# A change to a kernel

A Trainium2 kernel in raw Bass. Each change is traced through the code before it is run; then its result is given, and at the end why.

## The inputs

From the reference program:

~~~python
kernel_name = 'mk_adaln_ffn_d2_seqx_r8_6b408c'
~~~

The reference program's inputs, by name, type and shape:

~~~text
x: float32 [8, 256, 128]
cond_1024: float32 [8, 128]
L0_cond_weight: float32 [128, 128]
L0_ffn_Wqkv: float32 [6, 128, 3072]
L0_ffn_q_scale: float32 [6, 64]
L0_ffn_k_scale: float32 [6, 64]
L0_ffn_Wo: float32 [6, 1024, 128]
L0_ffn_ln_g: float32 [6, 128]
L0_ffn_ln_b: float32 [6, 128]
L0_ffn_W1: float32 [6, 128, 682]
L0_ffn_b1: float32 [6, 682]
L0_ffn_W2: float32 [6, 341, 128]
L0_ffn_b2: float32 [6, 128]
L1_cond_weight: float32 [256, 256]
L1_cond_bias: float32 [256]
L1_ffn_weight: float32 [128, 128]
L1_ffn_bias: float32 [128]
~~~

## The kernel

This version passes the check below. Parts that the changes do not touch are left out, as marked.

~~~python
from contextlib import ExitStack
import numpy as np
import concourse.bass as bass
from concourse import mybir
ALU = mybir.AluOpType
ACT = mybir.ActivationFunctionType
AX = mybir.AxisListType
F32 = mybir.dt.float32
BF16 = mybir.dt.bfloat16
I32 = mybir.dt.int32
P = 128
B, T, D = 8, 256, 128
L = 6
HEADS, DH = 16, 64
INNER = HEADS * DH
W = 32
FF = 341
FB = [(0, 128), (128, 128), (256, 85)]
NG, GB = 2, 4
CH, NC = 64, 4
UT = GB * CH
HP = HEADS // 2
NW = T // W
CREDIT = 3
NEG = -1e30
TB = 32
MAGIC = float(1.5 * 2 ** 20)
def rope_tables():
# ... lines 29 to 35 left out
    scale = (base[None, :] ** power[:, None]).astype(np.float32)
    scale = np.concatenate([scale, scale], -1)
# ... lines 38 to 42 left out
    return np.ascontiguousarray(np.tile(tabs, (GB, 1, 1, 1))).astype(np.float32)
def window_masks():
# ... lines 45 to 48 left out
    return np.ascontiguousarray(np.tile(np.stack([first, usual], 1), (GB, 1, 1))).astype(np.float32)
def build(nc, xT, condT, w_cond, wq, wk, wv, scales, wo, w1, w2, smalls, w_cell, b_cell, w_out, b_out,
          tables, masks, ident, outT):
    with ExitStack() as ctx:
        def sb(name, shape, dt=F32):
            return ctx.enter_context(nc.sbuf_tensor(name, shape, dt))
        def sem(name):
            return ctx.enter_context(nc.semaphore(name))
        big = ctx.enter_context(nc.psum_tensor("big", [P, 3, 1024], F32))
        low = ctx.enter_context(nc.psum_tensor("low", [P, 2, 512], F32))
# ... lines 59 to 93 left out
        kT = [sb(f"kT{g}", [P, 3, HP, GB, W]) for g in range(NG)]
# ... lines 95 to 144 left out
        k_kept = [sem(f"k_kept{g}") for g in range(NG)]
# ... lines 146 to 167 left out
        N_LOADS = 14
        UNITS = [(l, c, g) for l in range(L) for c in range(NC) for g in range(NG)]
        N = len(UNITS)
        def after(n):
            return n + 1 + CREDIT
        def stages(i):
            return [u if 0 <= u < N else None for u in (i, i - 1, i - 2, i - 3)]
# ... lines 175 to 178 left out
        def parts(u, tokens, shifted):
            _, c, g = UNITS[u]
            w = 2 * c
            for rows, now, then, last in ((slice(0, 64), slice(0, W), slice(0, W), 0),
                                          (slice(64, P), slice(0, W - 1), slice(1, W), 0),
                                          (slice(64, P), slice(W - 1, W), slice(0, 1), 1)):
                yield (rows, [by[rows, :, :, now] for by in tokens],
                       [by[rows, g, w + last:w + last + 2, :, then] for by in shifted])
        block = ctx.enter_context(nc.Block())
        @block.sync
        def _(sp):
            for dst, src in ((xf[:], xT), (cnd[:, 0, :], condT), (wc_s[:], w_cond), (base_tab[:], tables),
# ... lines 191 to 195 left out
                             (sc_s[:].rearrange("p l k d -> p (l k d)"),
                              scales.rearrange("l k d -> (l k d)").partition_broadcast(P))):
                sp.dma_start(dst, src).then_inc(loaded, 16)
            def load_part(l, k, name):
                sp.dma_start(wqkv_s[:, INNER * k:INNER * (k + 1)], (wq, wk, wv)[k][l]).then_inc(s_w[name], 16)
            def load_wo(l):
                sp.dma_start(wo_s[:].rearrange("p k n -> p (k n)"), wo[l]).then_inc(s_w["wo"], 16)
            def load_w1(l):
                sp.dma_start(w1_s[:], w1[l]).then_inc(s_w["w1"], 16)
            def load_w2(l):
                sp.dma_start(w2_s[:].rearrange("p k n -> p (k n)"), w2[l]).then_inc(s_w["w2"], 16)
            load_part(0, 1, "K")
            load_part(0, 0, "Q")
# ... lines 209 to 211 left out
            load_w2(0)
            def more(u):
                return u is not None and u + 1 < N and UNITS[u + 1][0] != UNITS[u][0]
            for i in range(N + 3):
                a, b, t, z = stages(i)
                if more(z):
                    sp.wait_ge(s["mm_Y"], after(z))
                    load_wo(UNITS[z + 1][0])
                if t is not None:
                    sp.wait_ge(s["mm_O1"], after(t))
                    sp.dma_start(v[UNITS[t][2]][:, 0, :], v[UNITS[t][2]][:, 2, :]).then_inc(v_kept[UNITS[t][2]], 16)
                if b is not None:
                    sp.wait_ge(s["mm_S1"], after(b))
                    sp.dma_start(kT[UNITS[b][2]][:, 0], kT[UNITS[b][2]][:, 2]).then_inc(k_kept[UNITS[b][2]], 16)
                if more(a):
                    sp.wait_ge(s["mm_K1"], after(a))
                    load_part(UNITS[a + 1][0], 1, "K")
                if more(z):
                    sp.wait_ge(s["mm_H2"], after(z))
                    load_w1(UNITS[z + 1][0])
                if more(b):
                    sp.wait_ge(s["mm_V0"], after(b))
                    load_part(UNITS[b + 1][0], 2, "V")
                if more(z):
                    sp.wait_ge(s["mm_Z"], after(z))
                    load_w2(UNITS[z + 1][0])
                if more(a):
                    sp.wait_ge(s["mm_Q1"], after(a))
                    load_part(UNITS[a + 1][0], 0, "Q")
            sp.sem_inc(stored, 16)
            with sp.Fori(0, NC) as k:
                sp.wait_ge(fin_ready, k + 1)
                sp.dma_start(outT[:, bass.ds(k * (CH * B), CH * B)], fin[:]).then_inc(stored, 16)
            sp.wait_ge(stored, 16 * (NC + 1))
        @block.gpsimd
        def _(pool):
# ... lines 248 to 264 left out
            for g in range(NG):
                pool.sem_inc(k_kept[g], 16)
                pool.sem_inc(v_kept[g], 16)
            def add(name, u):
                buf = "KQ".index(name[0])
                pool.wait_ge(s["rope_" + name], after(u))
                pool.tensor_tensor(rot[:, buf, :], rot[:, buf, :], rot2[:, buf, :],
                                   ALU.add).then_inc(s["add_" + name], 1)
            def newton(name, u):
                t = ORDER.index(name)
                pool.wait_ge(s["over_" + name], after(u))
                pool.tensor_tensor(ssf[:, t, :], over[:, t, :], floor[:], ALU.add).then_inc(s["n0_" + name], 1)
                pool.wait_ge(s["ex_" + name], after(u))
                pool.tensor_tensor(rr[:, t, :], r0[:, t, :], r0[:, t, :], ALU.mult).then_inc(s["n1_" + name], 1)
                pool.wait_ge(s["n0_" + name], after(u))
                pool.wait_ge(s["n1_" + name], after(u))
                pool.tensor_tensor(rr[:, t, :], rr[:, t, :], ssf[:, t, :], ALU.mult).then_inc(s["n2_" + name], 1)
                pool.wait_ge(s["n2_" + name], after(u))
                pool.tensor_tensor(rr[:, t, :], three_halves[:], rr[:, t, :], ALU.subtract).then_inc(s["n3_" + name], 1)
                pool.wait_ge(s["n3_" + name], after(u))
                pool.tensor_tensor(rn[:, t, :], rr[:, t, :], r0[:, t, :], ALU.mult).then_inc(s["norm_" + name], 1)
            def scale(name, u):
                t, buf = ORDER.index(name), "KQ".index(name[0])
                pool.wait_ge(s["norm_" + name], after(u))
                pool.wait_ge(s["add_" + name], after(u))
                pool.tensor_tensor(kv_order(rot[:, buf, :]), kv_order(rot[:, buf, :]),
                                   rn[:, t, :].unsqueeze(2).broadcast_to([P, HEADS, DH]),
                                   ALU.mult).then_inc(s["scaled_" + name], 1)
            def normalise(w, u):
                pool.wait_ge(s[f"rec{w}"], after(u))
                pool.tensor_tensor(prob[:, w], prob[:, w],
                                   rs[:, w, :].unsqueeze(2).broadcast_to([P, HEADS, 2 * W]),
                                   ALU.mult).then_inc(s[f"prob{w}"], 1)
            def make_tables(u):
                l, c, _ = UNITS[u]
                j = u // NG
                if u >= 2 * NG:
                    pool.wait_ge(s["rope_Q1"], after(u - NG - 1))
                    pool.wait_ge(s["rope_K1"], after(u - NG - 1))
                for k in range(2):
                    pool.tensor_tensor(
                        tab[:, j % 2, 2 * k:2 * k + 2], base_tab[:, 2 * k:2 * k + 2, 2 * c:2 * c + 2],
                        sc_s[:, l, k, :].unsqueeze(1).unsqueeze(1).broadcast_to([P, 2, 2, DH]),
                        ALU.mult).then_inc(tables_ready, 1)
            def finish(u):
                _, c, g = UNITS[u]
                pool.wait_ge(s["x_ready"], after(u))
                of = xf[:, GB * g:GB * g + GB, CH * c:CH * c + CH].rearrange("p b (w i) -> p w b i", w=2)
                pool.wait_ge(s["norm_Q1"], after(min(u + 3, N - 1)))
                pool.wait_ge(s["prob1"], after(min(u + 2, N - 1)))
                pool.wait_ge(s["scaled_Q1"], after(min(u + 2, N - 1)))
                done = 3 * (u - (L - 1) * UPL)
                for k, (rows, (to,), (new,)) in enumerate(parts(u, [of], [x])):
                    if done + k > 0:
                        pool.wait_ge(xf_ready, done + k)
                    pool.tensor_tensor(to, to, new, ALU.add).then_inc(xf_ready, 1)
                pool.wait_ge(xf_ready, done + 3)
            pool.wait_ge(loaded, 16 * N_LOADS)
            make_tables(0)
            pool.wait_ge(ready, 2)
            for i in range(N + 3):
                a, b, t, z = stages(i)
                if b is not None:
                    scale("Q1", b)
                    normalise(0, b)
                if a is not None:
                    add("K0", a)
                    newton("K0", a)
                    scale("K0", a)
                    add("Q0", a)
                    newton("Q0", a)
                    scale("Q0", a)
                    if a % NG == NG - 1 and a + 1 < N:
                        make_tables(a + 1)
                    newton("K1", a)
                    add("K1", a)
                    scale("K1", a)
                if b is not None:
                    normalise(1, b)
                if a is not None:
                    add("Q1", a)
                    newton("Q1", a)
                if z is not None and UNITS[z][0] == L - 1:
                    finish(z)
        @block.tensor
        def _(pe):
            pe.wait_ge(dve_at, 5)
            pe.matmul(low[:, 0, 0:B], wc2[:], cnd[:, 2, :], start=True, stop=True).then_inc(pe_at, 1)
# ... lines 353 to 359 left out
            pe.matmul(big[64:P, 2, 0:B], wc_s[:, 64:P], xm[:, :, T], start=True, stop=True,
                      skip_group_check=True).then_inc(pe_at, 1)
            def project(name, slot, u):
                l, c, g = UNITS[u]
                w, k = int(name[1]), "QKV".index(name[0])
                pe.wait_ge(s_w[name[0]], 16 * (l + 1))
                for half in range(2):
                    mm = pe.matmul(big[:, slot, 512 * half:512 * half + 512],
                                   x[:, g, 2 * c + w].rearrange("p b i -> p (b i)"),
                                   wqkv_s[:, INNER * k + 512 * half:INNER * k + 512 * half + 512],
                                   start=True, stop=True)
                mm.then_inc(s["mm_" + name], 1)
            def turn(name, slot, u):
                pe.wait_ge(s["scaled_" + name], after(u))
                for hp in range(HP):
                    mm = pe.transpose(big[:, slot, 128 * hp:128 * hp + 128],
                                      rot[:, "KQ".index(name[0]), 128 * hp:128 * hp + 128], id_f[:])
                mm.then_inc(s["tr_" + name], 1)
            def scores(w, slot, part, u):
                l, c, g = UNITS[u]
                if part == 0:
                    pe.wait_ge(s[f"cp_Q{w}"], after(u))
                    pe.wait_ge(s[f"cp_K{w}"], after(u))
                    if w == 0:
                        pe.wait_ge(k_kept[g], 16 * (u // NG + 1))
                    for r in range(2):
                        pe.matmul(big[:, slot, 512 * r:512 * r + 512], id_b[:],
                                  mask[:, min(2 * c + w, 1)].rearrange("p h j -> p (h j)"),
                                  start=True, stop=False, skip_group_check=True)
                for hp in range(4 * part, 4 * part + 4):
                    for b in range(GB):
                        for r in range(2):
                            mm = pe.matmul(
                                big[32 * b:32 * b + 32, slot, 512 * r + 64 * hp:512 * r + 64 * hp + 64],
                                qT[64 * r:64 * r + 64, w, hp, b, :],
                                kT[g][64 * r:64 * r + 64, w:w + 2, hp, b, :],
                                start=False, stop=True, skip_group_check=True)
                if part == 1:
                    mm.then_inc(s[f"mm_S{w}"], 1)
            def attend(w, slot, first, part, u):
                g = UNITS[u][2]
                if first == 0 and part == 0:
                    pe.wait_ge(s[f"probT{w}"], after(u))
                    pe.wait_ge(s["cp_V0"], after(u))
                    if w == 0:
                        pe.wait_ge(v_kept[g], 16 * (u // NG + 1))
                if first == 1 and part == 0:
                    pe.wait_ge(s[f"mm_half{w}"], after(u))
                for q in range(2 * part, 2 * part + 2):
                    for half in range(2):
                        for row in range(4):
                            h = 4 * q + row
                            for b in (first, first + 2):
                                mm = pe.matmul(
                                    big[32 * row:32 * row + 32, slot, 256 * b + 64 * q:256 * b + 64 * q + 64],
                                    probT[32 * b:32 * b + 32, w, h % 2, h // 2, half, :],
                                    v[g][32 * b:32 * b + 32, w + half, DH * h:DH * h + DH],
                                    start=(half == 0), stop=(half == 1), skip_group_check=True)
                if part == 1:
                    mm.then_inc(s[f"mm_half{w}" if first == 0 else f"mm_O{w}"], 1)
            def project_out(u):
                pe.wait_ge(s_w["wo"], 16 * (UNITS[u][0] + 1))
                pe.wait_ge(s["oT0"], after(u))
                pe.wait_ge(s["oT1"], after(u))
                pe.wait_ge(s["x_ready"], after(u - 1))
                for k in range(8):
                    mm = pe.matmul(bank_y, wo_s[:, k, :],
# ... lines 427 to 429 left out
            def centre(u):
                _, c, g = UNITS[u]
                pe.wait_ge(s["x1_ready"], after(u))
                pe.wait_ge(s["hid2"], after(u - 1))
                pe.matmul(bank_xc, center_w[:], x1[:, g, 2 * c:2 * c + 2].rearrange("p w b i -> p (w b i)"),
                          start=True, stop=True, skip_group_check=True).then_inc(s["mm_xc"], 1)
            def variance(u):
                pe.wait_ge(s["xcs_ready"], after(u))
                pe.wait_ge(bias_ready, UNITS[u][0] + 1)
                pe.matmul(bank_var, spread_w[:], xcs[:], start=True, stop=True,
                          skip_group_check=True).then_inc(s["mm_var"], 1)
            def biases(u):
                l = UNITS[u][0]
                pe.wait_ge(s_w["w1"], 16 * (l + 1))
                for k, (f0, fn) in enumerate(FB):
                    for half in range(2):
                        mm = pe.matmul(bank_y[0:fn, 3 * half + k:3 * half + k + 1],
                                       w1_s[:, FF * half + f0:FF * half + f0 + fn], small_s[:, l, 1:2],
                                       start=True, stop=True, skip_group_check=True)
                mm.then_inc(mm_bias, 1)
            def widen(k, u):
                f0, fn = FB[k]
                pe.wait_ge(s_w["w1"], 16 * (UNITS[u][0] + 1))
                pe.wait_ge(s["xg_ready"], after(u))
                if k == 1:
                    pe.wait_ge(s["x1_ready"], after(u))
                    pe.wait_ge(s["lv_ready"], after(u))
                    pe.wait_ge(bias_ready, UNITS[u][0] + 1)
                if k == 2:
                    pe.wait_ge(s["hid0"], after(u))
                for half in (1, 0):
                    mm = pe.matmul(bank_h[k][0:fn, UT * half:UT * half + UT],
                                   w1_s[:, FF * half + f0:FF * half + f0 + fn], xg[:],
                                   start=(half == 1), stop=True, skip_group_check=True)
                mm.then_inc(s[f"mm_H{k}"], 1)
            def narrow(u):
                pe.wait_ge(s_w["w2"], 16 * (UNITS[u][0] + 1))
                for k, (f0, fn) in enumerate(FB):
                    pe.wait_ge(s[f"hid{k}"], after(u))
                for k, (f0, fn) in enumerate(FB):
                    mm = pe.matmul(bank_y, w2_s[0:fn, k, :], hh[0:fn, k, :],
                                   start=(k == 0), stop=(k == 2), skip_group_check=True)
                mm.then_inc(s["mm_Z"], 1)
            def starts(u):
                return u is not None and (u == 0 or UNITS[u - 1][0] != UNITS[u][0])
            pe.wait_ge(ready, 2)
            for i in range(N + 3):
                a, b, t, z = stages(i)
                if z is not None:
                    project_out(z)
                if b is not None:
                    pe.wait_ge(s["sq_Q1"], after(b))
                    pe.wait_ge(s["rope_Q1"], after(b))
                    scores(0, 2, 0, b)
                    scores(0, 2, 1, b)
                if t is not None:
                    attend(0, 0, 0, 0, t)
                    attend(0, 0, 0, 1, t)
                if z is not None:
                    centre(z)
                    if starts(z):
                        biases(z)
                if b is not None:
                    pe.wait_ge(s["cp_Q0"], after(b))
                    turn("K1", 1, b)
                if t is not None:
                    attend(0, 0, 1, 0, t)
                    attend(0, 0, 1, 1, t)
                if z is not None:
                    variance(z)
                if a is not None:
                    if a >= UPL:
                        pe.wait_ge(s["x_ready"], after(a - UPL))
                    pe.wait_ge(s["sub0"], after(a - 1))
                    project("K0", 2, a)
                    pe.wait_ge(s["cp_K1"], after(a - 1))
                    project("Q0", 1, a)
                if t is not None:
                    pe.wait_ge(s["oT0"], after(t))
                    attend(1, 0, 0, 0, t)
                    attend(1, 0, 0, 1, t)
                    attend(1, 0, 1, 0, t)
                    attend(1, 0, 1, 1, t)
                if b is not None:
                    if a is not None:
                        pe.wait_ge(s["sq_K0"], after(a))
                        pe.wait_ge(s["rope_K0"], after(a))
                    else:
                        pe.wait_ge(s["sub0"], after(b))
                    turn("Q1", 2, b)
                if z is not None:
                    widen(1, z)
                    widen(0, z)
                if b is not None:
                    pe.wait_ge(s["cp_Q1"], after(b))
                    scores(1, 2, 0, b)
                    scores(1, 2, 1, b)
                    pe.wait_ge(s["oT1"], after(b - 1))
                    project("V1", 0, b)
                if a is not None:
                    pe.wait_ge(s["sq_Q0"], after(a))
                    pe.wait_ge(s["rope_Q0"], after(a))
                    project("K1", 1, a)
                if z is not None:
                    widen(2, z)
                if a is not None:
                    pe.wait_ge(s["sub1"], after(a - 1))
                    turn("K0", 2, a)
                if b is not None:
                    pe.wait_ge(s["cp_V1"], after(b))
                    project("V0", 0, b)
                if z is not None:
                    narrow(z)
                if a is not None:
                    pe.wait_ge(s["cp_K0"], after(a))
                    project("Q1", 2, a)
                    pe.wait_ge(s["sq_K1"], after(a))
                    pe.wait_ge(s["rope_K1"], after(a))
                    turn("Q0", 1, a)
            def input_part(k, blk, half):
                out = big[:, 0, 512 * blk:512 * blk + 512].rearrange("p (t q b) -> p t q b", q=2, b=B)[:, :, half, :]
                pe.matmul(out, cellb[:, D * half:D * half + D], ones[:].rearrange("p (t b) -> p t b", b=B),
                          start=(half == 0), stop=False, skip_group_check=True)
                pe.matmul(out, cellx[:, D * half:D * half + D],
                          xf[:, :, bass.ds(k * CH + TB * blk, TB)].rearrange("p b t -> p t b"),
                          start=False, stop=False, skip_group_check=True)
# ... lines 556 to 619 left out
        def _(act):
            def load_set(number):
                act.add_instruction(mybir.InstLoadActFuncSet(name=nc.get_next_instruction_name(),
                                                             act_func_set_id=number))
# ... lines 624 to 629 left out
            act.activation(cnd[:, 4, :], cnd[:, 3, :], ACT.Exp, scale=-0.5).then_inc(act_at, 1)
            def squares(name, slot, u):
                last = name[0] + ("1" if name[1] == "0" else "0")
                act.wait_ge(s["mm_" + name], after(u))
                act.wait_ge(s["ss_" + last], after(u - 1 if name[1] == "0" else u))
                act.activation(sq[:, "KQ".index(name[0]), :], big[:, slot, :],
                               ACT.Square).then_inc(s["sq_" + name], 1)
            def norms(name, u):
                t = ORDER.index(name)
                act.wait_ge(s["ss_" + name], after(u))
                act.activation(over[:, t, :], ss[:, t, :], ACT.Relu, bias=consts[:, 3:4]).then_inc(s["over_" + name], 1)
                act.wait_ge(s["over_" + name], after(u))
                act.activation(lg[:, t, :], over[:, t, :], ACT.Ln, bias=consts[:, 4:5],
                               scale=float(2 ** 20)).then_inc(s["ln_" + name], 1)
                act.wait_ge(s["ln_" + name], after(u))
                act.activation(r0[:, t, :], lg[:, t, :], ACT.Exp, bias=consts[:, 0:1],
                               scale=-0.5).then_inc(s["ex_" + name], 1)
            def keep_q(w, slot, u):
                act.wait_ge(s[f"tr_Q{w}"], after(u))
                act.wait_ge(s[f"mm_S{w}"], after(u - 1))
                act.activation(qT[:, w].rearrange("p h b i -> p (h b i)"), big[:, slot, :],
                               ACT.Copy).then_inc(s[f"cp_Q{w}"], 1)
            def keep_k(w, slot, u):
                g = UNITS[u][2]
                act.wait_ge(s[f"tr_K{w}"], after(u))
                act.wait_ge(s["mm_S1"], after(u - NG))
                if w == 1:
                    act.wait_ge(k_kept[g], 16 * (u // NG + 1))
                act.activation(kT[g][:, 1 + w].rearrange("p h b i -> p (h b i)"), big[:, slot, :],
                               ACT.Copy).then_inc(s[f"cp_K{w}"], 1)
            def keep_v(w, slot, u):
                g = UNITS[u][2]
                act.wait_ge(s[f"mm_V{w}"], after(u))
                act.wait_ge(s["mm_O1"], after(u - NG))
                if w == 1:
                    act.wait_ge(v_kept[g], 16 * (u // NG + 1))
                act.activation(v[g][:, 1 + w, :], big[:, slot, :], ACT.Copy).then_inc(s[f"cp_V{w}"], 1)
            def exponents(w, u):
                act.wait_ge(s[f"sub{w}"], after(u))
                act.activation(prob[:, w], prob[:, w], ACT.Exp, scale=16.0).then_inc(s[f"exp{w}"], 1)
            def centred_squares(u):
                act.wait_ge(s["mm_xc"], after(u))
                act.wait_ge(s["mm_var"], after(u - 1))
                act.activation(xcs[:], bank_xc, ACT.Square).then_inc(s["xcs_ready"], 1)
            def deviations(u):
                act.wait_ge(s["mm_var"], after(u))
                act.activation(lv[:], bank_var, ACT.Ln, bias=consts[:, 1:2]).then_inc(s["lv_ready"], 1)
                act.wait_ge(s["lv_ready"], after(u))
                act.wait_ge(s["xg_ready"], after(u - 1))
                act.activation(rv[:], lv[:], ACT.Exp, scale=-0.5).then_inc(s["rv_ready"], 1)
            def gelu(k, u):
                l, fn = UNITS[u][0], FB[k][1]
                act.wait_ge(s[f"mm_H{k}"], after(u))
                act.wait_ge(bias_ready, l + 1)
                act.wait_ge(s[f"hid{k}"], after(u - 1))
                act.activation(gl[0:fn, k, :], bank_h[k][0:fn, UT:2 * UT], ACT.Gelu,
                               bias=bias1[0:fn, l, 3 + k:4 + k]).then_inc(s[f"glu{k}"], 1)
            for i in range(N + 3):
                a, b, t, z = stages(i)
                if t is not None:
                    exponents(1, t)
                if b is not None:
                    norms("K1", b)
                    squares("Q1", 2, b)
                    keep_q(0, 1, b)
                if t is not None:
                    keep_v(0, 0, t)
                if b is not None:
                    norms("Q1", b)
                if z is not None:
                    centred_squares(z)
                if b is not None:
                    keep_k(1, 1, b)
                    exponents(0, b)
                if a is not None:
                    squares("K0", 2, a)
                if z is not None:
                    deviations(z)
                if a is not None:
                    squares("Q0", 1, a)
                    norms("K0", a)
                if b is not None:
                    keep_q(1, 2, b)
                if a is not None:
                    norms("Q0", a)
                if z is not None:
                    load_set(GELU_SET)
                    gelu(0, z)
                    gelu(1, z)
                if b is not None:
                    keep_v(1, 0, b)
                if a is not None:
                    squares("K1", 1, a)
                if z is not None:
                    gelu(2, z)
                    load_set(LN_EXP_SET)
                if a is not None:
                    keep_k(0, 2, a)
            for g in range(NG):
                act.wait_ge(k_kept[g], 16 * (L * NC + 1))
                act.wait_ge(v_kept[g], 16 * (L * NC + 1))
            act.wait_ge(ready, 2)
            act.sem_inc(gate_ready, 1)
            with act.Fori(0, NC) as k:
# ... lines 734 to 739 left out
        def _(dve):
# ... lines 741 to 811 left out
            def rope(name, slot, u):
                l, c, g = UNITS[u]
                w, kind, buf, j = int(name[1]), 2 * (name[0] == "K"), "KQ".index(name[0]), u // NG
                src = kv_order(big[:, slot, :])
                last = name[0] + ("1" if name[1] == "0" else "0")
                dve.wait_ge(s["sq_" + name], after(u))
                dve.wait_ge(s["tr_" + last], after(u - 1 if w == 0 else u))
                dve.wait_ge(tables_ready, 2 * (j + 1))
                def table(k):
                    return tab[:, j % 2, k, w:w + 1, :].broadcast_to([P, HEADS, DH])
                dve.tensor_tensor(kv_order(rot[:, buf, :]), src, table(kind), ALU.mult)
                dve.tensor_tensor(rot2[:, buf, :].rearrange("p (h q x) -> p h q x", q=2, x=DH // 2)[:, :, ::-1, :],
                                  src.rearrange("p h (q x) -> p h q x", q=2),
                                  table(kind + 1).rearrange("p h (q x) -> p h q x", q=2),
                                  ALU.mult).then_inc(s["rope_" + name], 1)
            def sums(name, u):
                t, buf = ORDER.index(name), "KQ".index(name[0])
                dve.wait_ge(s["sq_" + name], after(u))
                dve.wait_ge(s["norm_" + name], after(u - 1))
                dve.tensor_reduce(ss[:, t, :], kv_order(sq[:, buf, :]), AX.X, ALU.add).then_inc(s["ss_" + name], 1)
            def row_max(w, slot, u):
                dve.wait_ge(s[f"mm_S{w}"], after(u))
                dve.tensor_reduce(mx[:, w, :], kv_order(big[:, slot, :]), AX.X, ALU.max).then_inc(s[f"max{w}"], 1)
            def below_max(w, slot, u):
                dve.wait_ge(s[f"max{w}"], after(u))
                dve.wait_ge(s[f"probT{w}"], after(u - 1))
                dve.tensor_tensor(prob[:, w], kv_order(big[:, slot, :]), mx[:, w, :].unsqueeze(2).broadcast_to([P, HEADS, 2 * W]),
                                  ALU.subtract).then_inc(s[f"sub{w}"], 1)
            def softmax_sums(w, u):
                dve.wait_ge(s[f"exp{w}"], after(u))
                dve.tensor_reduce(sm[:, w, :], prob[:, w], AX.X, ALU.add).then_inc(s[f"sum{w}"], 1)
                dve.wait_ge(s[f"sum{w}"], after(u))
                dve.reciprocal(rs[:, w, :], sm[:, w, :]).then_inc(s[f"rec{w}"], 1)
            def turn_probs(w, u):
                dve.wait_ge(s[f"prob{w}"], after(u))
                dve.wait_ge(s[f"mm_O{w}"], after(u - 1))
                dve.transpose(probT[:, w].rearrange("p r h q i -> p (r h q i)"),
                              prob[:, w].rearrange("p h j -> p (h j)")).then_inc(s[f"probT{w}"], 1)
            def turn_out(w, slot, u):
                dve.wait_ge(s[f"mm_O{w}"], after(u))
                dve.wait_ge(s["mm_Y"], after(u - 1))
                dve.transpose(oT[:, w].rearrange("p b q e i -> p (b q e i)"), big[:, slot, :]).then_inc(s[f"oT{w}"], 1)
            def residual1(u):
                dve.wait_ge(s["mm_Y"], after(u))
                dve.wait_ge(s["mm_xc"], after(u - 1))
                for rows, (y,), (of, to) in parts(u, [by_window(bank_y)], [x, x1]):
                    ins = dve.tensor_tensor(to, y, of, ALU.add)
                ins.then_inc(s["x1_ready"], 1)
            def layer_bias(u):
                l = UNITS[u][0]
                dve.wait_ge(mm_bias, l + 1)
                dve.tensor_tensor(bias1[:, l, :], bank_y[:, 0:6], small_s[:, l, 2:8], ALU.add).then_inc(bias_ready, 1)
            def normed(u):
                dve.wait_ge(s["rv_ready"], after(u))
                dve.wait_ge(s["mm_H2"], after(u - 1))
                dve.scalar_tensor_tensor(xg[:], bank_xc, small_s[:, UNITS[u][0], 0:1], rv[:], ALU.mult,
                                         ALU.mult).then_inc(s["xg_ready"], 1)
            def gated(k, u):
                l, fn = UNITS[u][0], FB[k][1]
                dve.wait_ge(s[f"glu{k}"], after(u))
                dve.wait_ge(s["mm_Z"], after(u - 1))
                dve.scalar_tensor_tensor(hh[0:fn, k, :], bank_h[k][0:fn, 0:UT], bias1[0:fn, l, k:k + 1],
                                         gl[0:fn, k, :], ALU.add, ALU.mult).then_inc(s[f"hid{k}"], 1)
            def residual2(u):
                l = UNITS[u][0]
                dve.wait_ge(s["mm_Z"], after(u))
                for rows, (z,), (of, to) in parts(u, [by_window(bank_y)], [x1, x]):
                    ins = dve.scalar_tensor_tensor(to, z, small_s[rows, l, 8:9], of, ALU.add, ALU.add)
                ins.then_inc(s["x_ready"], 1)
            for i in range(N + 3):
                a, b, t, z = stages(i)
                if a is not None:
                    rope("K0", 2, a)
                    sums("K0", a)
                if z is not None:
                    normed(z)
                if a is not None:
                    sums("Q0", a)
                if t is not None:
                    turn_out(1, 0, t)
                if a is not None:
                    rope("Q0", 1, a)
                if b is not None:
                    row_max(1, 2, b)
                if z is not None:
                    gated(0, z)
                if b is not None:
                    below_max(1, 2, b)
                if z is not None:
                    gated(1, z)
                if a is not None:
                    sums("K1", a)
                if z is not None:
                    gated(2, z)
                if a is not None:
                    rope("K1", 1, a)
                if z is not None:
                    residual2(z)
                if b is not None:
                    softmax_sums(1, b)
                if a is not None:
                    rope("Q1", 2, a)
                if b is not None:
                    turn_probs(0, b)
                if t is not None:
                    residual1(t)
                if a is not None:
                    row_max(0, 2, a)
                    sums("Q1", a)
                    below_max(0, 2, a)
                if b is not None:
                    turn_probs(1, b)
                if t is not None:
                    if t == 0 or UNITS[t - 1][0] != UNITS[t][0]:
                        layer_bias(t)
                if b is not None:
                    turn_out(0, 0, b)
                if a is not None:
                    softmax_sums(0, a)
            dve.wait_ge(s["x_ready"], after(N - 1))
            dve.wait_ge(xf_ready, 3 * NC * NG)
            dve.sem_inc(h_ready, 1)
            states = big[:, 1, 0:512].rearrange("p (k j) -> p k j", j=32)
            def turned(k):
                dve.wait_ge(xd_tr, k + 1)
                dve.tensor_copy(xdT[:], big[:, 2, 0:512]).then_inc(xd_ready, 1)
            def finish(k):
                dve.wait_ge(out_mm, k + 1)
                dve.wait_ge(stored, 16 * (k + 1))
                dve.scalar_tensor_tensor(fin[:].rearrange("p (t b) -> p t b", b=B),
                                         big[:, 2, 512:1024].rearrange("p (t b) -> p t b", b=B), bo_s[:],
                                         xf[:, :, bass.ds(k * CH, CH)].rearrange("p b t -> p t b"),
                                         ALU.add, ALU.add).then_inc(fin_ready, 1)
            def cell_steps(k, before):
                for t in range(CH):
# ... lines 947 to 950 left out
                    dve.wait_ge(gate_ready, n + 2)
                    dve.scalar_tensor_tensor(kept, update, 1.0, hist[:, t, :], ALU.add, ALU.mult).then_inc(parts_ready, 1)
                    dve.scalar_tensor_tensor(new, update, -1.0, candidate, ALU.add, ALU.mult).then_inc(parts_ready, 1)
                    dve.wait_ge(parts_ready, 2 * n + 2)
                    dve.scalar_tensor_tensor(hist[:, t + 1, :], kept, 0.5, new, ALU.mult,
# ... lines 956 to 982 left out
QSTEPS = 14
STEP_WARMERS = 3
TURN_AT = 16
OUT_AT = 19
LN_EXP_SET = 6
GELU_SET = 10
CELL_AT = 24
ORDER = ("K0", "Q0", "K1", "Q1")
UPL = NC * NG
def kernel(x, cond_1024, L0_cond_weight, L0_ffn_Wqkv, L0_ffn_q_scale, L0_ffn_k_scale, L0_ffn_Wo,
# ... lines 993 to 1018 left out
    for name, t in ins.items():
        arrays[name] = np.ascontiguousarray(t)
        aps[name] = nc.dram_tensor(name, arrays[name].shape, F32, kind="ExternalInput").ap()
    outT = nc.dram_tensor("outT", (P, T * B), F32, kind="ExternalOutput").ap()
# ... lines 1023 to 1026 left out
~~~

## The check

Each version is built for the chip and then run in the instruction-level simulator with its race detector on. The run must end, and the outputs must be finite and agree with the reference within bounds. A version can fail by a data race, a semaphore race, a deadlock, NaN or inf, wrong values, a read of memory that it has not written, or a refusal by the build. The simulator fills memory that was never written with NaN and refuses most reads of bytes that still belong to an earlier tile.

## Change 1, to the kernel above

~~~diff
--- before.py
+++ after.py
@@ -217,27 +217,27 @@
                 if more(z):
                     sp.wait_ge(s["mm_Y"], after(z))
                     load_wo(UNITS[z + 1][0])
+                if more(a):
+                    sp.wait_ge(s["mm_K1"], after(a))
+                    load_part(UNITS[a + 1][0], 1, "K")
+                if more(b):
+                    sp.wait_ge(s["mm_V1"], after(b))
+                    load_part(UNITS[b + 1][0], 2, "V")
+                if b is not None:
+                    sp.wait_ge(s["mm_S1"], after(b))
+                    sp.dma_start(kT[UNITS[b][2]][:, 0], kT[UNITS[b][2]][:, 2]).then_inc(k_kept[UNITS[b][2]], 16)
+                if more(z):
+                    sp.wait_ge(s["mm_H1"], after(z))
+                    load_w1(UNITS[z + 1][0])
+                if more(a):
+                    sp.wait_ge(s["mm_Q1"], after(a))
+                    load_part(UNITS[a + 1][0], 0, "Q")
                 if t is not None:
                     sp.wait_ge(s["mm_O1"], after(t))
                     sp.dma_start(v[UNITS[t][2]][:, 0, :], v[UNITS[t][2]][:, 2, :]).then_inc(v_kept[UNITS[t][2]], 16)
-                if b is not None:
-                    sp.wait_ge(s["mm_S1"], after(b))
-                    sp.dma_start(kT[UNITS[b][2]][:, 0], kT[UNITS[b][2]][:, 2]).then_inc(k_kept[UNITS[b][2]], 16)
-                if more(a):
-                    sp.wait_ge(s["mm_K1"], after(a))
-                    load_part(UNITS[a + 1][0], 1, "K")
-                if more(z):
-                    sp.wait_ge(s["mm_H2"], after(z))
-                    load_w1(UNITS[z + 1][0])
-                if more(b):
-                    sp.wait_ge(s["mm_V0"], after(b))
-                    load_part(UNITS[b + 1][0], 2, "V")
                 if more(z):
                     sp.wait_ge(s["mm_Z"], after(z))
                     load_w2(UNITS[z + 1][0])
-                if more(a):
-                    sp.wait_ge(s["mm_Q1"], after(a))
-                    load_part(UNITS[a + 1][0], 0, "Q")
             sp.sem_inc(stored, 16)
             with sp.Fori(0, NC) as k:
                 sp.wait_ge(fin_ready, k + 1)
@@ -310,9 +310,8 @@
                 _, c, g = UNITS[u]
                 pool.wait_ge(s["x_ready"], after(u))
                 of = xf[:, GB * g:GB * g + GB, CH * c:CH * c + CH].rearrange("p b (w i) -> p w b i", w=2)
-                pool.wait_ge(s["norm_Q1"], after(min(u + 3, N - 1)))
+                pool.wait_ge(s["scaled_Q1"], after(min(u + 3, N - 1)))
                 pool.wait_ge(s["prob1"], after(min(u + 2, N - 1)))
-                pool.wait_ge(s["scaled_Q1"], after(min(u + 2, N - 1)))
                 done = 3 * (u - (L - 1) * UPL)
                 for k, (rows, (to,), (new,)) in enumerate(parts(u, [of], [x])):
                     if done + k > 0:
@@ -324,9 +323,6 @@
             pool.wait_ge(ready, 2)
             for i in range(N + 3):
                 a, b, t, z = stages(i)
-                if b is not None:
-                    scale("Q1", b)
-                    normalise(0, b)
                 if a is not None:
                     add("K0", a)
                     newton("K0", a)
@@ -336,14 +332,18 @@
                     scale("Q0", a)
                     if a % NG == NG - 1 and a + 1 < N:
                         make_tables(a + 1)
+                    add("K1", a)
                     newton("K1", a)
-                    add("K1", a)
                     scale("K1", a)
                 if b is not None:
+                    normalise(0, b)
+                if a is not None:
+                    newton("Q1", a)
+                    add("Q1", a)
+                if b is not None:
                     normalise(1, b)
                 if a is not None:
-                    add("Q1", a)
-                    newton("Q1", a)
+                    scale("Q1", a)
                 if z is not None and UNITS[z][0] == L - 1:
                     finish(z)
         @block.tensor
@@ -400,7 +400,7 @@
                 g = UNITS[u][2]
                 if first == 0 and part == 0:
                     pe.wait_ge(s[f"probT{w}"], after(u))
-                    pe.wait_ge(s["cp_V0"], after(u))
+                    pe.wait_ge(s[f"cp_V{w}"], after(u))
                     if w == 0:
                         pe.wait_ge(v_kept[g], 16 * (u // NG + 1))
                 if first == 1 and part == 0:
@@ -475,77 +475,90 @@
             pe.wait_ge(ready, 2)
             for i in range(N + 3):
                 a, b, t, z = stages(i)
+                if b is not None:
+                    pe.wait_ge(s["oT1"], after(b - 2))
+                    project("V0", 2, b)
+                    scores(0, 0, 0, b)
+                    scores(0, 0, 1, b)
+                if a is not None:
+                    if a >= UPL:
+                        pe.wait_ge(s["x_ready"], after(a - UPL))
+                    pe.wait_ge(s["sq_Q1"], after(a - 1))
+                    pe.wait_ge(s["rope_Q1"], after(a - 1))
+                    project("K0", 1, a)
                 if z is not None:
                     project_out(z)
                 if b is not None:
-                    pe.wait_ge(s["sq_Q1"], after(b))
-                    pe.wait_ge(s["rope_Q1"], after(b))
-                    scores(0, 2, 0, b)
-                    scores(0, 2, 1, b)
+                    pe.wait_ge(s["cp_V0"], after(b))
+                    turn("K1", 2, b)
+                if a is not None:
+                    pe.wait_ge(s["sub0"], after(a - 1))
+                    project("Q0", 0, a)
                 if t is not None:
-                    attend(0, 0, 0, 0, t)
-                    attend(0, 0, 0, 1, t)
+                    if b is not None:
+                        pe.wait_ge(s["cp_K1"], after(b))
+                    else:
+                        pe.wait_ge(s["oT1"], after(t - 1))
+                    attend(0, 2, 0, 0, t)
+                    attend(0, 2, 0, 1, t)
                 if z is not None:
                     centre(z)
                     if starts(z):
                         biases(z)
-                if b is not None:
-                    pe.wait_ge(s["cp_Q0"], after(b))
-                    turn("K1", 1, b)
-                if t is not None:
-                    attend(0, 0, 1, 0, t)
-                    attend(0, 0, 1, 1, t)
-                if z is not None:
-                    variance(z)
-                if a is not None:
-                    if a >= UPL:
-                        pe.wait_ge(s["x_ready"], after(a - UPL))
-                    pe.wait_ge(s["sub0"], after(a - 1))
-                    project("K0", 2, a)
-                    pe.wait_ge(s["cp_K1"], after(a - 1))
-                    project("Q0", 1, a)
-                if t is not None:
-                    pe.wait_ge(s["oT0"], after(t))
-                    attend(1, 0, 0, 0, t)
-                    attend(1, 0, 0, 1, t)
-                    attend(1, 0, 1, 0, t)
-                    attend(1, 0, 1, 1, t)
                 if b is not None:
                     if a is not None:
                         pe.wait_ge(s["sq_K0"], after(a))
                         pe.wait_ge(s["rope_K0"], after(a))
                     else:
+                        pe.wait_ge(s["sq_Q1"], after(b))
+                        pe.wait_ge(s["rope_Q1"], after(b))
+                    turn("Q1", 1, b)
+                if z is not None:
+                    variance(z)
+                if t is not None:
+                    attend(0, 2, 1, 0, t)
+                    attend(0, 2, 1, 1, t)
+                if a is not None:
+                    pe.wait_ge(s["cp_Q1"], after(a - 1))
+                    project("K1", 1, a)
+                if b is not None:
+                    if a is not None:
+                        pe.wait_ge(s["sq_Q0"], after(a))
+                        pe.wait_ge(s["rope_Q0"], after(a))
+                    else:
                         pe.wait_ge(s["sub0"], after(b))
-                    turn("Q1", 2, b)
-                if z is not None:
+                    project("V1", 0, b)
+                if z is not None:
+                    widen(0, z)
+                if a is not None:
+                    pe.wait_ge(s["oT0"], after(a - 2))
+                    turn("K0", 2, a)
+                if b is not None:
+                    pe.wait_ge(s["cp_V1"], after(b))
+                    scores(1, 0, 0, b)
+                    scores(1, 0, 1, b)
+                if z is not None:
+                    widen(2, z)
                     widen(1, z)
-                    widen(0, z)
-                if b is not None:
-                    pe.wait_ge(s["cp_Q1"], after(b))
-                    scores(1, 2, 0, b)
-                    scores(1, 2, 1, b)
-                    pe.wait_ge(s["oT1"], after(b - 1))
-                    project("V1", 0, b)
-                if a is not None:
-                    pe.wait_ge(s["sq_Q0"], after(a))
-                    pe.wait_ge(s["rope_Q0"], after(a))
-                    project("K1", 1, a)
-                if z is not None:
-                    widen(2, z)
-                if a is not None:
-                    pe.wait_ge(s["sub1"], after(a - 1))
-                    turn("K0", 2, a)
-                if b is not None:
-                    pe.wait_ge(s["cp_V1"], after(b))
-                    project("V0", 0, b)
-                if z is not None:
-                    narrow(z)
-                if a is not None:
-                    pe.wait_ge(s["cp_K0"], after(a))
-                    project("Q1", 2, a)
+                if t is not None:
+                    if a is not None:
+                        pe.wait_ge(s["cp_K0"], after(a))
+                    else:
+                        pe.wait_ge(s["oT0"], after(t))
+                    attend(1, 2, 0, 0, t)
+                    attend(1, 2, 0, 1, t)
+                if a is not None:
                     pe.wait_ge(s["sq_K1"], after(a))
                     pe.wait_ge(s["rope_K1"], after(a))
-                    turn("Q0", 1, a)
+                    project("Q1", 1, a)
+                if t is not None:
+                    attend(1, 2, 1, 0, t)
+                    attend(1, 2, 1, 1, t)
+                if a is not None:
+                    pe.wait_ge(s["sub1"], after(a - 1))
+                    turn("Q0", 0, a)
+                if z is not None:
+                    narrow(z)
             def input_part(k, blk, half):
                 out = big[:, 0, 512 * blk:512 * blk + 512].rearrange("p (t q b) -> p t q b", q=2, b=B)[:, :, half, :]
                 pe.matmul(out, cellb[:, D * half:D * half + D], ones[:].rearrange("p (t b) -> p t b", b=B),
@@ -686,45 +699,45 @@
                                bias=bias1[0:fn, l, 3 + k:4 + k]).then_inc(s[f"glu{k}"], 1)
             for i in range(N + 3):
                 a, b, t, z = stages(i)
-                if t is not None:
-                    exponents(1, t)
-                if b is not None:
-                    norms("K1", b)
-                    squares("Q1", 2, b)
-                    keep_q(0, 1, b)
-                if t is not None:
-                    keep_v(0, 0, t)
-                if b is not None:
-                    norms("Q1", b)
+                if a is not None:
+                    squares("K0", 1, a)
+                if b is not None:
+                    exponents(0, b)
+                    keep_k(1, 2, b)
+                if a is not None:
+                    squares("Q0", 0, a)
                 if z is not None:
                     centred_squares(z)
                 if b is not None:
-                    keep_k(1, 1, b)
-                    exponents(0, b)
-                if a is not None:
-                    squares("K0", 2, a)
+                    keep_q(1, 1, b)
+                if a is not None:
+                    norms("K0", a)
                 if z is not None:
                     deviations(z)
                 if a is not None:
-                    squares("Q0", 1, a)
-                    norms("K0", a)
-                if b is not None:
-                    keep_q(1, 2, b)
-                if a is not None:
                     norms("Q0", a)
                 if z is not None:
                     load_set(GELU_SET)
+                if b is not None:
+                    keep_v(1, 0, b)
+                if z is not None:
                     gelu(0, z)
+                if a is not None:
+                    squares("K1", 1, a)
+                    keep_k(0, 2, a)
+                if z is not None:
+                    gelu(2, z)
                     gelu(1, z)
-                if b is not None:
-                    keep_v(1, 0, b)
-                if a is not None:
-                    squares("K1", 1, a)
-                if z is not None:
-                    gelu(2, z)
                     load_set(LN_EXP_SET)
                 if a is not None:
-                    keep_k(0, 2, a)
+                    norms("K1", a)
+                    squares("Q1", 1, a)
+                if b is not None:
+                    exponents(1, b)
+                if a is not None:
+                    keep_q(0, 0, a)
+                    keep_v(0, 2, a)
+                    norms("Q1", a)
             for g in range(NG):
                 act.wait_ge(k_kept[g], 16 * (L * NC + 1))
                 act.wait_ge(v_kept[g], 16 * (L * NC + 1))
@@ -881,53 +894,51 @@
             for i in range(N + 3):
                 a, b, t, z = stages(i)
                 if a is not None:
-                    rope("K0", 2, a)
+                    rope("K0", 1, a)
+                    sums("Q0", a)
+                if z is not None:
+                    if z == 0 or UNITS[z - 1][0] != UNITS[z][0]:
+                        layer_bias(z)
+                if a is not None:
                     sums("K0", a)
+                    rope("Q0", 0, a)
+                if t is not None:
+                    turn_out(0, 2, t)
                 if z is not None:
                     normed(z)
-                if a is not None:
-                    sums("Q0", a)
                 if t is not None:
-                    turn_out(1, 0, t)
-                if a is not None:
-                    rope("Q0", 1, a)
-                if b is not None:
-                    row_max(1, 2, b)
+                    turn_probs(1, t)
+                if b is not None:
+                    softmax_sums(0, b)
                 if z is not None:
                     gated(0, z)
-                if b is not None:
-                    below_max(1, 2, b)
-                if z is not None:
+                if a is not None:
+                    rope("K1", 1, a)
+                if b is not None:
+                    row_max(1, 0, b)
+                if a is not None:
+                    sums("K1", a)
+                if b is not None:
+                    below_max(1, 0, b)
+                if z is not None:
+                    gated(2, z)
                     gated(1, z)
-                if a is not None:
-                    sums("K1", a)
-                if z is not None:
-                    gated(2, z)
-                if a is not None:
-                    rope("K1", 1, a)
+                if t is not None:
+                    turn_out(1, 2, t)
+                if a is not None:
+                    rope("Q1", 1, a)
                 if z is not None:
                     residual2(z)
-                if b is not None:
+                if a is not None:
+                    sums("Q1", a)
+                    row_max(0, 0, a)
+                if b is not None:
+                    turn_probs(0, b)
                     softmax_sums(1, b)
                 if a is not None:
-                    rope("Q1", 2, a)
-                if b is not None:
-                    turn_probs(0, b)
+                    below_max(0, 0, a)
                 if t is not None:
                     residual1(t)
-                if a is not None:
-                    row_max(0, 2, a)
-                    sums("Q1", a)
-                    below_max(0, 2, a)
-                if b is not None:
-                    turn_probs(1, b)
-                if t is not None:
-                    if t == 0 or UNITS[t - 1][0] != UNITS[t][0]:
-                        layer_bias(t)
-                if b is not None:
-                    turn_out(0, 0, b)
-                if a is not None:
-                    softmax_sums(0, a)
             dve.wait_ge(s["x_ready"], after(N - 1))
             dve.wait_ge(xf_ready, 3 * NC * NG)
             dve.sem_inc(h_ready, 1)
~~~

### Trace

1. The hunks, in the diff's order.
- SP: the order of loads and keep copies changes. The V part now waits `mm_V1` instead of `mm_V0`, and w1 waits `mm_H1` instead of `mm_H2`.
- Pool `finish`: waits `scaled_Q1` of u+3; `norm_Q1` of u+3 and `scaled_Q1` of u+2 go.
- Pool loop: `scale("Q1")` moves from stage b into stage a; `normalise(0, b)` moves later; K1 and Q1 swap add and newton.
- PE `attend`: waits `cp_V{w}` instead of `cp_V0`.
- PE loop: new order, new slots of `big` (0, 1, 2, two banks each), new guards.
- ACT and DVE loops: new order, new slots; `layer_bias` goes from stage t to z.

2. Do the slots agree across engines?
- Slot 1 holds K0, K1, Q1 and turned Q1. ACT has `squares("K0", 1, a)`, `squares("K1", 1, a)`, `squares("Q1", 1, a)`, `keep_q(1, 1, b)`; DVE ropes use 1.
- Slot 0 holds Q0, V1, both scores and turned Q0. Readers are `squares("Q0", 0, a)`, `rope("Q0", 0, a)`, `keep_v(1, 0, b)`, `row_max(·, 0, ·)`, `below_max(·, 0, ·)`, `keep_q(0, 0, a)`.
- Slot 2 holds V0, turned K1, turned K0 and attention. Readers are `keep_v(0, 2, a)`, `keep_k(1, 2, b)`, `keep_k(0, 2, a)`, `turn_out(·, 2, t)`.
All pairs match.

3. Is each slot free when PE overwrites it? Middle trip i=10: a=10, b=9, t=8, z=7.
- Slot 2: V0(9) waits `oT1` of b-2=7, the last attention there. Turn K1(9) waits `cp_V0`(9). attend0(8) waits `cp_K1`(9). Turn K0(10) waits `oT0` of a-2=8. attend1(8) waits `cp_K0`(10).
- Slot 1: K0(10) waits `sq_Q1`(9) and `rope_Q1`(9). Turn Q1(9) waits sq and rope of K0(10). K1(10) waits `cp_Q1`(9). Q1(10) waits sq and rope of K1(10).
- Slot 0: `scores(0, 0, 0, b)` waits `cp_Q0`(9). Q0(10) waits `sub0`(9). V1(9) waits sq and rope of Q0(10). scores1(9) waits `cp_V1`(9). Turn Q0(10) waits `sub1`(9).
Every reader of each occupant is covered; `sub` follows `max` by a wait.

4. The ends. At i=0, a-1 and a-2 give targets 3 and 2, within the credit of 3 that `after` builds in; `ready` is waited first. At i=N (a None) turn Q1 waits sq and rope of Q1(b), V1 waits `sub0`(b), attend1 waits `oT0`(t). At i=N+1 attend0 waits `oT1`(t-1). These name the previous occupants.

5. Can row tiles collide in attention? `first` 0 and 1 put different row tiles in one bank. The Trainium skill's PSUM page says such writes at the same time raise a collision. `pe.wait_ge(s[f"mm_half{w}"], after(u))` still stands before the second half, although other PE work now lies between.

6. Is x overwritten while unit u+2 (same g, since NG=2) still reads it? `parts` makes residual2(u) write window 2c+2, position 0, which K, Q and V of u+2 read. Those projections are in trips u+2 and u+3. V0 and V1 of b=u+2 precede `narrow(z)` of u in trip u+3, and residual2 waits `mm_Z`(u). The TensorE page says matmuls complete in program order, so the reads are over.

7. V and keep copies. attend0 reads v[0:2], attend1 v[1:3], so `cp_V0` then `cp_V1` fits. keep_v(0, a) waits `mm_O1`(a-2), issued in trip a. keep_v(1, b) waits `v_kept` at 16*(u//2+1), given by the copy for b-2 in SP's previous trip. Successive copies per g are ordered through scores0 or attend0, so no two in flight share a semaphore. kT behaves alike.

8. Weight reloads. V1 now follows V0, so `mm_V1` covers both. Widen order is 0, 2, 1, so `mm_H1` is last. SP's waits run Y, K1, V1, S1, H1, Q1, O1, Z, which is PE's own order.

9. Does `normed` overwrite xg too early? It waits `mm_H2`(u-1), yet widen(1, u-1) now comes after H2. `normed` also waits `rv_ready`(u), which needs `mm_var`(u), issued on PE after widen(1, u-1). In-order completion shuts this gap.

10. The low banks; their definitions are left out. widen(2) waits `hid0`, and every widen waits `xg_ready`, which implies rv, lv, var and `bias_ready`. narrow waits all three hids. So H order 0, 2, 1 needs no new guard. `layer_bias(z)` reads `bank_y` after `mm_bias`; variance waits `bias_ready` before PE writes again. Gated reads of bias1 follow `glu`, which waited `bias_ready`.

11. Single buffers. below_max(0, a) overwrites prob[0] after `probT0`(b), issued just before it. below_max(1, b) waits `probT1`(t), issued earlier in the trip; its prob1(t) came from Pool's previous trip. turn_probs(0, b) waits `mm_O0`(t). rot waits for the previous turn, which implies add and scale. squares wait for the other window's sums. keep_q waits the prior scores. rs is safe since exp follows sub, which followed probT.

12. Deadlock at i=10? Where a layer starts, DVE `layer_bias(z)` sits behind rope K0 and sums Q0 of a, needing only PE up to Q0(a) and turn K1(b), all before biases. rope Q0 needs turn Q1(9), whose scaled_Q1 came from Pool trip 9. turn_out(0, 8) needs attend0, then turn K0 proceeds; rope K1 follows; scores1 follows from `cp_V1`, and H2, H1 follow from hid0. rope Q1 needs turn Q0(10), needing `sub1`(9), earlier on DVE.

13. The wrap is the tightest part. ACT `keep_v(0, 2, a)` precedes `norms("Q1", a)` and needs V0(10), PE trip 11's first act, needing `oT1`(8), already issued on DVE. Pool's newton Q1(10) waits there, but normalise(0, 9) came before it, so DVE's turn_probs(0, 9) passes. DVE's row_max(0, 10) needs scores0 in trip 11, needing only `cp_Q0`, `cp_K0` and `k_kept`. normalise(1, 9) follows, then scale Q1(10), wanted at PE's turn Q1 in trip 11. residual1(8) needs project_out in trip 11, behind K0(11), which waits `rope_Q1`(10), done. No cycle appears.

14. `finish(z)` waits scaled_Q1 of u+3=a, just issued by Pool; at the tail min(…, N-1) holds. Activation sets: gelus stay between the two loads with only Copy and Square beside them; Exp and Ln users lie outside, except none in between. Tables: `rope_Q1` of u-3 still covers the buffer j-2.

15. Weighing: no fault was found. The riskiest access is the xg overwrite after the H order changed, closed by `act.wait_ge(s["mm_var"], after(u))`, with the wrap of V0 into ACT's previous trip next, closed by `pe.wait_ge(s["oT1"], after(b - 2))`. The left-out bank definitions are the residual doubt. The forecast is a pass.

Verdict before the run: it passes the check (chance of passing: 88 in 100).

### Result

The version failed with a data race.

~~~text
PsumBankConflict: PSUM bank conflict (core 0): Activation READ(big) and the earlier PE WRITE(big) both use PSUM bank 2, partitions 0-31, and nothing orders them: the earlier instruction is PE instruction #23 and engine Activation is only synchronized with PE instructions through #20.
Prior Instruction I-3943 :  PE Matmult wait:S[load_K]>=16 out=[dt.float32@big_set+1024:[[3072, 128], [1, 512]]] in=[dt.float32@wqkv_s_set+1024:[[3072, 128], [1, 512]], dt.float32@x_set+128:[[2304, 128], [1, 128]]] start_tensor_calc=True stop_tensor_calc=True tile_size=(128, 128) tile_position=(0, 0) 
Current Instruction I-29587 : ACT Activation wait:S[ss_K1]>=3 out=[dt.float32@sq_set:[[2048, 128], [1, 1024]]] in=[dt.float32@big_set+1024:[[3072, 128], [1, 1024]], 0, 1, 0] func=ActivationFunctionType.Square  update:S[sq_K0]++1
~~~

## Trying a fix

The current instruction is `squares("K0", 1, 0)`: it increments `sq_K0` and reads `big` at 1024. The prior one, PE #23, reads `x_set+128`, window 1, so it is the first half of `project("K1", 1, 0)`. K0 and Q0 take #19 to #22. In trip 0 `b` is None, so `turn("Q1", 1, b)` and its `sq_K0`/`rope_K0` waits are skipped; `cp_Q1` of -1 is met by credit. The new slot order set this off. Slot 2 has the same slip: V0(0) and V0(1) waive `cp_K0`, because attention for `t` is absent in trips 0 and 1, and turned K0(1) overwrites turned K1(0) without `cp_K1`(0). A repair must name these occupants before PE overwrites them; waits beside the writes cover every trip.

~~~diff
--- before.py
+++ after.py
@@ -478,4 +478,5 @@
                 if b is not None:
                     pe.wait_ge(s["oT1"], after(b - 2))
+                    pe.wait_ge(s["cp_K0"], after(b))
                     project("V0", 2, b)
                     scores(0, 0, 0, b)
@@ -521,4 +522,6 @@
                 if a is not None:
                     pe.wait_ge(s["cp_Q1"], after(a - 1))
+                    pe.wait_ge(s["sq_K0"], after(a))
+                    pe.wait_ge(s["rope_K0"], after(a))
                     project("K1", 1, a)
                 if b is not None:
@@ -533,4 +536,5 @@
                 if a is not None:
                     pe.wait_ge(s["oT0"], after(a - 2))
+                    pe.wait_ge(s["cp_K1"], after(a - 1))
                     turn("K0", 2, a)
                 if b is not None:
~~~

The four waits order K1(0) after both readers of K0(0), and the early V0 and turned K0 writes after the copies of slot 2. In middle trips PE has already waited for the same counts, and the awaited ACT and DVE work depends only on earlier PE instructions, so no cycle is expected. Left-out bank definitions and setup, or another startup fault hidden behind the first, remain the risk; a pass is likely. Chance of passing: 85 in 100.

The patched version passed the check.

The run confirms that the check is clean with all four waits; no hunk was tested alone, and the patched version was not run on a chip. The patch cures the fault and keeps the schedule. "overwrites turned K1(0) without `cp_K1`(0)" is no gap: PE already waits `cp_Q1`(0) before K1(1), and ACT issues `keep_k(1, 2, b)` before `keep_q(1, 1, b)`. That third hunk is redundant.

## Why change 1 failed

A wait whose target the initial credit already meets orders nothing, by the arithmetic of `after`. Before the change K1 stood behind `sq_Q0` and `rope_Q0` of its own unit, and V0 behind `cp_V1`(b), neither a matter of credit. On a chip, the Trainium skill's PSUM page has a TensorE write meeting a ScalarE read of one bank and quadrant raise a collision with wrong data, and an early overwrite loses K0.

The trace in hindsight. Step 4 went wrong. It noted that the targets are "3 and 2, within the credit of 3" and took that as safety, and it checked alternate guards only at the tail, i=N and i=N+1. For K1, step 3 listed only "K1(10) waits `cp_Q1`(9)", which protects slot 1 because Q1(9) was turned between K0(10) and K1(10). At i=0 that turn does not run, and K0(0) is the occupant.

Step 3's "`oT1` of b-2=7, the last attention there" likewise fails for V0(0) and V0(1): in the trip before each, `t` is None, so turned K0 is the last occupant, and its `cp_K0` wait comes after V0, in `scores`. The patched version closes this gap too. Step 15 repeats the error when it names that `oT1` wait as what closes the wrap of V0.

The printed loop showed both. The original kernel put `pe.wait_ge(s["sq_Q0"], after(a))` and the `rope_Q0` wait before K1 under `if a is not None:`, a same-unit guard needing no credit.

To carry over. When a software-pipelined schedule re-slots PSUM, list each slot's occupants for the first and last trips with the absent stages removed, and require order, by a wait or through one already made, after the readers of the actual previous occupant. A wait that the initial semaphore credit already satisfies puts no reader of the slot before the new write.
